# A change to a kernel

A Trainium2 kernel in raw Bass. Each change is traced through the code before it is run; then its result is given, and at the end why.

## The inputs

From the reference program:

~~~python
kernel_name = 'mk_xattn_ffn_d1_seqx_r4_10a197'
~~~

The reference program's inputs, by name, type and shape:

~~~text
x: float32 [16, 112, 256]
ctx_1024: float32 [16, 375, 256]
L0_xattn_w_sim: float32 [768]
L0_xattn_b_sim: float32 [1]
L0_xattn_W_qv: float32 [1024, 256]
L0_xattn_b_qv: float32 [256]
L0_ffn_ln1_w: float32 [4, 256]
L0_ffn_ln2_w: float32 [4, 256]
L0_ffn_wq: float32 [4, 256, 1024]
L0_ffn_wk: float32 [4, 256, 256]
L0_ffn_wv: float32 [4, 256, 256]
L0_ffn_wo: float32 [4, 1024, 256]
L0_ffn_wr: float32 [4, 256, 8]
L0_ffn_wg: float32 [4, 8, 256, 512]
L0_ffn_wu: float32 [4, 8, 256, 512]
L0_ffn_wd: float32 [4, 8, 512, 256]
~~~

## The kernel

This version passes the check below. Parts that the changes do not touch are left out, as marked.

~~~python
from contextlib import ExitStack
import concourse.bass as bass
from concourse import mybir
ALU = mybir.AluOpType
ACT = mybir.ActivationFunctionType
AX_X = mybir.AxisListType.X
F32 = mybir.dt.float32
BF16 = mybir.dt.bfloat16
U32 = mybir.dt.uint32
I32 = mybir.dt.int32
B, S, D = 16, 112, 256
CTX = 375
CR = 125
CB = CTX // CR
L, NH, NKV, HD = 4, 16, 4, 64
# ... lines 16 to 19 left out
PB = 2
NP = B // PB
# ... lines 22 to 45 left out
C_ID, C_H = 0, 128
# ... lines 47 to 93 left out
        self.engine, self.sem, self.base, self.n = engine, sem, base, 0
# ... lines 95 to 98 left out
def xattn_ffn(nc, x, ctx_1024, w_sim, b_sim, W_qv, b_qv, ln1_w, ln2_w, wq, wk, wv, wo, wr, wg, wu, wd, const, out):
    with ExitStack() as stack:
# ... lines 101 to 112 left out
        at = [0]
# ... lines 114 to 134 left out
        batt_top, batt_neg, batt_sum, batt_rec = (part(NP, 2) for _ in range(4))
# ... lines 136 to 155 left out
        prob = parena[0:S, :].rearrange("q (n k) -> q n k", n=NH)
# ... lines 157 to 173 left out
        ident = cst[:, C_ID:C_ID + 128]
# ... lines 175 to 186 left out
        at[0] = 0
# ... lines 188 to 218 left out
        ps = stack.enter_context(nc.psum_tensor("ps", [128, 8, 512], F32))
# ... lines 220 to 240 left out
        p_v, p_qk, p_sc, p_pt, p_ot, p_wo, p_t2, p_lg, p_t1, p_rt = (sem(n) for n in (
            "p_v", "p_qk", "p_sc", "p_pt", "p_ot", "p_wo", "p_t2", "p_lg", "p_t1", "p_rt"))
        a_v, a_exp, a_pt, a_ot, a_sq1, a_xn1, a_t1, a_sq2, a_t2, a_rt = (sem(n) for n in (
            "a_v", "a_exp", "a_pt", "a_ot", "a_sq1", "a_xn1", "a_t1", "a_sq2", "a_t2", "a_rt"))
        a_rank = sem("a_rank")
        d_rope, d_max, d_norm, d_wo, d_lg, d_x, d_yr, d_oh, d_rt, d_pos, d_te, d_out, d_gate = (sem(n) for n in (
            "d_rope", "d_max", "d_norm", "d_wo", "d_lg", "d_x", "d_yr", "d_oh", "d_rt", "d_pos", "d_te", "d_out", "d_gate"))
# ... lines 248 to 269 left out
        def _(sp):
# ... lines 271 to 332 left out
            def layer_io(l, last):
# ... lines 334 to 336 left out
                if not last:
                    sp.wait_ge(p_sc, l * 32 + 4 * (NP - 2) + 4)
# ... lines 339 to 381 left out
                if not last:
                    sp.wait_ge(p_v, l * NP + NP)
# ... lines 384 to 419 left out
        def _(pool):
# ... lines 421 to 487 left out
            def attention(l):
                for b in range(B):
                    g, odd = b // 2, b % 2
                    if odd and g + 2 < NP:
# ... lines 492 to 496 left out
                    if g + 1 < NP:
                        for m in (2, 3, 4) if odd else (1,):
# ... lines 499 to 595 left out
        def _(pe):
            pe.wait_ge(ld_const, 16)
            def turn(b):
                pe.wait_ge(ld_dec[b % DECS], (b // DECS + 1) * 16)
                for k in range(KD):
                    for c in range(CB):
                        last = pe.transpose(ps[:, k, c * CR:c * CR + CR],
                                            dec[b % DECS][:, c, :].rearrange("p (m k) -> p k m", k=KD)[:, k], ident[0:CR, 0:CR])
                    last.then_inc(xT_done, 1)
                pe.wait_ge(enc_ready, b + 1)
                for k in range(KD):
                    last = pe.transpose(ps[:, 2, k * S:k * S + S],
                                        enc[:, b, :].rearrange("p (m k) -> p k m", k=KD)[:, k], ident[0:S, 0:S])
# ... lines 609 to 617 left out
            def batt_rows(m):
                pe.wait_ge(max_ready, 4 * m + 4)
                return pe.transpose(ps[0:2, 4, BT_ROW:BT_ROW + S], simmax[:, 2 * m:2 * m + 2], ident[0:S, 0:S])
            def batt_columns(m):
# ... lines 622 to 624 left out
                return pe.transpose(ps[0:S, 4, BT_COL:BT_COL + 2], batt_row, ident[0:2, 0:2])
# ... lines 626 to 633 left out
            def turn_attn(b):
                pe.wait_ge(attn_ready, b + 1)
                for c in range(CB):
                    last = pe.transpose(ps[0:CR, 4, c * S:c * S + S], attn[b % 2][:, c * CR:c * CR + CR], ident[0:S, 0:S])
# ... lines 638 to 648 left out
            def project(b, half):
                if half == 0:
                    if b == 0:
                        pe.wait_ge(ld_wq, 32)
                    else:
                        pe.wait_ge(r_ready, b)
                    pe.wait_ge(eh_ready, b + 1)
                else:
                    pe.wait_ge(wm_ready, b + 1)
                pieces = [(hqT[:, b % 4, k, :], wqv[:, 2 + k, :]) for k in range(KD)]
                pieces += [(ehT[:, b % 4, k, :], wqv[:, 4 + k, :]) for k in range(KD)]
                pieces += [(encT[:, b % 8, k, :], wmix[:, b % 2, k, :]) for k in range(KD)]
                for c in range(3 * half, 3 * half + 3):
                    last = pe.matmul(ps[0:S, 6, 0:D], pieces[c][0], pieces[c][1], start=(c == 0), stop=(c == 5))
                if half:
                    last.then_inc(p_done, 1)
            def norm_turn(l, g, k, bank, at):
                if k == 0:
                    pe.wait_ge(a_xn1, l * B + 2 * g + 2)
                for u in range(2):
                    last = pe.transpose(ps[:, bank, at + u * S:at + u * S + S],
                                        xn1[:, u, :].rearrange("p (m k) -> p k m", k=KD)[:, k], ident[0:S, 0:S])
                last.then_inc(p_t1, 1)
            def heads_of(l, g, m, bank):
                for x in range(2):
                    n = 2 * m + x
                    for k in range(KD):
                        last = pe.matmul(ps[:, bank, x * TN:x * TN + TN], wqk_s[:, k, n, :], xnT[:, g % 2, k, :],
                                         start=(k == 0), stop=(k == KD - 1))
                last.then_inc(p_qk, 1)
            def values(l, g, bank):
                for u in range(2):
                    for k in range(KD):
                        last = pe.matmul(ps[0:S, bank, u * D:u * D + NKV * HD], xnT[:, g % 2, k, u * S:u * S + S],
                                         wv_s[:, k, :], start=(k == 0), stop=(k == KD - 1))
                last.then_inc(p_v, 1)
            def score_out(b, p, j):
                return ps[0:S, score_bank(b, p) + j, 0:GN].rearrange("q (h k) -> q h k", h=4)
            def causal(b, p):
                for part, k0, k1 in ((0, 0, 64), (1, 64, S)):
                    for j in range(2):
                        js = slice(64 * j, 64 * j + 64)
                        pe.matmul(score_out(b, p, j)[:, :, k0:k1], causal_b[js, part, :],
                                  bc(rows_b[js, part, k0:k1], 1, [64, 4, k1 - k0]), start=(part == 0), stop=False)
            def products(l, b, p):
                g, u = b // 2, b % 2
                if p == 0:
                    pe.wait_ge(d_rope, l * 40 + g * LOADS + 1)
                pe.wait_ge(g_rope, l * 32 + g * 4 + 2 * p + 2)
                for i in range(4):
                    for j in range(2):
                        js = slice(64 * j, 64 * j + 64)
                        last = pe.matmul(score_out(b, p, j)[:, i, :], qT[g % 2][js, 4 * p + i, u * S:u * S + S],
                                         keys[g % 2][js, p, u * S:u * S + S], start=False, stop=(i == 3))
                last.then_inc(p_sc, 1)
            def scores(l, b, p):
# ... lines 705 to 719 stand in the diff
                        pe.wait_ge(d_lg, l * B + b)
                    for unit in range(4):
                        p, j = unit // 2, unit % 2
                        pe.wait_ge(a_pt, l * 64 + b * 4 + 2 * p + 2)
                        last = pe.matmul(ps[64 * j:64 * j + 64, 6 + p, 0:GN], v_s[:, b % 4, unit * HD:unit * HD + HD],
                                         probT[:, unit, :], start=True, stop=True)
                        if j == 1:
                            last.then_inc(p_ot, 1)
                def turn_x(b):
                    pe.wait_ge(d_wo, l * B + b + 1)
                    for k in range(KD):
                        last = pe.transpose(ps[:, 7, k * S:k * S + S],
                                            x_sb[:, b, 0:D].rearrange("p (m k) -> p k m", k=KD)[:, k], ident[0:S, 0:S])
                    last.then_inc(p_t2, 1)
                def route_logits(b):
                    pe.wait_ge(a_t2, l * B + b + 1)
                    for k in range(KD):
                        last = pe.matmul(ps[0:S, 7, TN:TN + E], x2T[:, k, :], wr_l[:, k, :],
                                         start=(k == 0), stop=(k == KD - 1))
                    last.then_inc(p_lg, 1)
                def out_project(b, p):
                    pe.wait_ge(a_ot, l * 32 + 2 * b + p + 1)
                    for i in range(4):
                        last = pe.matmul(ps[0:S, 6, 0:D], oT[:, p, i * S:i * S + S], wo_s[:, 4 * p + i, :],
                                         start=(p == 0 and i == 0), stop=(p == 1 and i == 3))
                    if p:
                        last.then_inc(p_wo, 1)
                def count_rows(h, bank):
                    pe.wait_ge(d_oh, l * NPART + h + 1)
                    N = (PARTS[h][1] - PARTS[h][0]) * TOPK
                    out_w = (N + 1) * E
                    hot = oh_b[h][:, :, :].rearrange("p a e -> p (a e)")
                    pe.matmul(ps[0:S, bank, RANKS:RANKS + out_w], ones_b[:, :], hot[:, 0:out_w], start=True, stop=False)
                    for n in range(2, N + 1):
                        pe.matmul(ps[0:S, bank, RANKS + n * E:RANKS + out_w], ones_b[:, :], hot[:, E:E + out_w - n * E],
                                  start=False, stop=False)
                    pe.matmul(ps[0:S, bank, RANKS:RANKS + out_w], low_b[:, :], hot[:, E:E + out_w], start=False, stop=True).then_inc(p_rt, 1)
                wr_l = wr_s[:, bass.ds(l, 1), :, :].rearrange("p a k e -> p (a k) e")
                def turn_tile(T, u, n, bank=5, at=0):
                    if isinstance(T, int) and WHOLE <= T < WHOLE + 2:
                        pe.wait_ge(ld_late[u], (l + 1) * 16)
                    else:
                        late_one = 0 if isinstance(T, int) and T < WHOLE else 1
                        pe.wait_ge(ld_xe[u], (l * (TILES[u] - 1) - late_one) * 16 + n * 16)
                    if not (isinstance(T, int) and T < 2):
                        pe.wait_ge(m_xT, l * NT + T)
                    for k in range(KD):
                        last = pe.transpose(ps[:, bank, at + k * SLOT:at + k * SLOT + SLOT],
                                            xe[u][:, 0:D].rearrange("p (m k) -> p k m", k=KD)[:, k], ident)
                    last.then_inc(m_tx, 1)
                def up(T, u, e, w, bank, done):
                    for k in range(KD):
                        last = pe.matmul(ps[:, bank, :], xeT[u][:, k, :], w[:, bass.ds(e * 1024 + k * 512, 512)],
                                         start=(k == 0), stop=(k == KD - 1))
                    last.then_inc(done, 1)
                def turn_hidden(T):
                    n = l * (EARLY + 1) + min(T, EARLY)
                    pe.wait_ge(m_h, l * NT + T + 1)
                    if T:
                        pe.wait_ge(m_hT, n)
                    for c in range(4):
                        last = pe.transpose(ps[:, 4, c * SLOT:c * SLOT + SLOT],
                                            hid.rearrange("p (h m w) -> p h w m", h=2, w=2)[:, c // 2, c % 2], ident)
                    last.then_inc(m_th, 1)
                def down(T, u, n, e):
                    if n is None:
                        pe.wait_ge(m_hT, l * (EARLY + 1) + min(T, EARLY) + 1)
                        rows = hidT
                    else:
                        pe.wait_ge(ld_hid[u], l * HID * 16 + n * 16)
                        rows = hidG[u].rearrange("p (h t w) -> p h w t", h=2, w=2)
                    if not (isinstance(T, int) and T == 0):
                        pe.wait_ge(m_y, l * NT + T)
                    for c in range(4):
                        chunk = rows[:, c, :] if n is None else rows[:, c // 2, c % 2, :]
                        last = pe.matmul(ps[:, 6, u * D:u * D + D], chunk, wd_s[:, bass.ds(e * 1024 + c * D, D)],
                                         start=(c == 0), stop=(c == 3))
                    last.then_inc(m_dn, 1)
                def expert_of(T):
                    return pe.value_load(tile_e[0:1, bass.ds(T, 1)], min_val=0, max_val=E - 1)
                def early_turns(T):
                    n = l + 1
                    if T == AHEAD + 3:
                        pe.wait_ge(d_rt, (l + 1) * (NPART - 1))
                        for k in range(KD):
                            norm_turn(n, 0, k, 7, k * TN)
                    if T == AHEAD + 7:
                        norm_turn(n, 1, 0, 5, 256)
                    if T == AHEAD + 8:
                        pe.wait_ge(a_t1, n * B + 3)
                        norm_turn(n, 1, 1, 5, 256)
                def early_heads(T):
                    n, m = l + 1, T - AHEAD - 3
                    if m == 0:
                        pe.wait_ge(aw_ready, n + 1)
                        pe.wait_ge(a_t1, n * B + 2)
                    if 0 < m < LOADS:
                        pe.wait_ge(d_rope, n * 40 + m)
                    if 0 <= m < LOADS:
                        heads_of(n, 0, m, 7)
                def iteration(b):
                    g, odd = b // 2, b % 2
                    more = g + 1 < NP
                    if b:
                        if odd and more and b > 1:
                            pe.wait_ge(d_rope, l * 40 + (g + 1) * LOADS + 1)
                        if not odd:
                            pe.wait_ge(d_rope, l * 40 + g * LOADS + LOADS - 1)
                        if b == B - 1:
                            pe.wait_ge(m_xT, l * NT + 2)
                        together = not odd and b != B - 2
                        causal(b, 0)
                        if not together:
                            products(l, b, 0)
                        if b == B - 2:
                            out_project(b - 1, 0)
                        if odd and more:
                            pe.wait_ge(d_rope, l * 40 + (g + 1) * LOADS + 2)
                        if not odd:
                            pe.wait_ge(d_rope, l * 40 + g * LOADS + LOADS)
                        if b == RANK_STEP + 1:
                            pe.wait_ge(a_rank, l + 1)
                        if b == MID_STEP + 1:
                            pe.wait_ge(d_rt, l * (NPART - 1) + 1)
                        causal(b, 1)
                        if together:
                            products(l, b, 0)
                        products(l, b, 1)
                        if b == 1:
                            pe.wait_ge(ld_wo, (l + 1) * 16 * 4)
                        if b == B - 1:
                            pe.wait_ge(ld_mw, (l + 1) * 16 * 3 * E)
                            pe.wait_ge(d_te, l * 2 + 1)
                            e0, e1 = expert_of(0), expert_of(1)
                        if b != B - 2:
                            out_project(b - 1, 0)
                        out_project(b - 1, 1)
                    if b == 0:
                        pe.wait_ge(ld_wv, (l + 1) * 16)
                        values(l, 0, 7)
                        pe.wait_ge(a_exp, l * 32 + 1)
                        pe.wait_ge(a_t1, l * B + 4)
                        heads_of(l, 1, 0, 2)
                    else:
                        pe.wait_ge(a_exp, l * 32 + 2 * b + 1)
                        if not odd:
                            values(l, g, 0)
                        elif more:
                            heads_of(l, g + 1, 2, 0)
# ... lines 869 to 875 stand in the diff
                        if not odd:
                            pe.wait_ge(a_exp, l * 32 + 2 * b + 1)
                            pe.wait_ge(a_t1, l * B + 2 * (g + 1) + 2)
                        heads_of(l, g + 1, 3 if odd else 0 if b else 1, 1 if b else 3)
                    elif odd:
                        up(0, 0, e0, wu_s, 1, m_u)
# ... lines 882 to 889 stand in the diff
                        pe.wait_ge(a_exp, l * 32 + 2 * b + 2)
                        if b:
                            heads_of(l, g + 1, 4 if odd else 1, 2)
                    else:
                        pe.wait_ge(a_exp, l * 32 + 2 * b + 2)
                        if odd:
                            up(1, 1, e1, wg_s, 2, m_g)
                    if b == RANK_STEP:
                        count_rows(0, 3)
                    if b == B - 2:
                        for T in range(2):
                            turn_tile(T, T, 1, 1, T * KD * SLOT)
                    if b == 0:
                        pe.wait_ge(moe_done, l + 1)
                    if not odd:
                        pe.wait_ge(a_v, l * NP + g + 1)
                    if odd and g + 2 < NP:
                        pe.wait_ge(a_pt, l * 64 + b * 4 + 3)
                        for k in range(KD):
                            norm_turn(l, g + 2, k, 4, k * TN)
                    weigh(b)
                def tile(T, u, n, first=False, early=False, end=False, count=False):
                    e = expert_of(T)
                    if not first:
                        pe.wait_ge(m_xT, l * NT + T + 1)
                        pe.wait_ge(m_h, l * NT + T - 1)
                        up(T, u, e, wg_s, 2 * u, m_g)
                        if isinstance(T, int) and T <= EARLY:
                            turn_hidden(T - 1)
                        if isinstance(T, int) and T == EARLY + 1:
                            turn_tile(T + 1, 1 - u, n)
                    if count:
                        pe.wait_ge(d_lg, (l + 1) * B)
                        count_rows(2, 7)
                    if early:
                        early_turns(T)
                    up(T, u, e, wu_s, 2 * u + 1, m_u)
                    if first:
                        turn_x(B - 1)
                    if not end and not (isinstance(T, int) and T == EARLY + 1):
                        turn_tile(T + 1, 1 - u, n)
                    if early:
                        early_heads(T)
                    if early and end:
                        pe.wait_ge(m_h, l * NT + NT - 1)
                        scores(l + 1, 0, 0)
                    if isinstance(T, int) and T <= EARLY:
                        down(T - 1, 1 - u, None, expert_of(T - 1))
                    elif not (isinstance(T, int) and T == EARLY + 1):
                        down(T - 2, u, n - 1 - u - EARLY // 2, expert_of(T - 2))
                    if first:
                        route_logits(B - 1)
                def pair(i):
                    tile(i * 2, 0, i + 1)
                    tile(i * 2 + 1, 1, i + 2)
                for b in range(B):
                    iteration(b)
                turn_hidden(0)
                for p in range(2):
                    out_project(B - 1, p)
                tile(1, 1, 2, first=True)
                tile(2, 0, 2, count=True)
                tile(3, 1, 3)
                for i in range(2, WHOLE // 2):
# ... lines 954 to 966 left out
            for i in range(-2, B):
# ... lines 968 to 989 left out
                if i >= HEAD_STEP:
                    if i > HEAD_STEP:
                        pe.wait_ge(d_rope, i - HEAD_STEP)
                    heads_of(0, 0, i - HEAD_STEP, 7)
                if i >= 0:
                    attend(i)
            contexts(NP - 1).then_inc(aT_done, 1)
            for half in range(2):
                project(B - 3, half)
# ... lines 999 to 1003 left out
            for half in range(2):
                project(B - 2, half)
            pe.wait_ge(d_rope, LOADS)
            scores(0, 0, 1)
            for half in range(2):
                project(B - 1, half)
# ... lines 1010 to 1013 left out
        def _(act):
# ... lines 1015 to 1063 left out
            def norm_in(l, g):
                act.wait_ge(g_r1, l * NP + g + 1)
# ... lines 1066 to 1074 left out
            def copy_values(l, g, bank):
                act.wait_ge(p_v, l * NP + g + 1)
                c = g % 2 * 2
                act.activation(v_s[:, c:c + 2, :], ps[0:S, bank, :].rearrange("p (u n) -> p u n", u=2), ACT.Copy).then_inc(a_v, 1)
            def exponents(l, b, p, n0=0, n1=8):
                act.wait_ge(d_max, l * 32 + 2 * b + p + 1)
                for n in range(8 * p + n0, 8 * p + n1):
                    bank, h = n // 4 + score_bank(b, p) - 2 * p, n % 4
                    last = act.activation(prob[:, n, :], ps[0:S, bank, h * S:h * S + S], ACT.Exp,
                                          bias=nmax[:, b % 2, n:n + 1], accum_out=rsum[:, b % 2, n:n + 1])
                if n1 == 8:
                    last.then_inc(a_exp, 1)
            def layer(l, last_layer):
                def copy_probs(b, unit):
                    act.wait_ge(p_pt, l * 64 + b * 4 + unit + 1)
                    act.activation(probT[:, unit, :], ps[0:S, 4 + unit % 2, 0:GN], ACT.Copy).then_inc(a_pt, 1)
# ... lines 1091 to 1093 left out
                def square_out(b):
                    act.wait_ge(d_wo, l * B + b + 1)
                    if b:
                        act.wait_ge(a_sq2, l * B + b)
                    act.activation(xsq[:, 1, :], x_sb[:, b, 0:D], ACT.Square, scale=1.0 / 16,
                                   accum_out=ms2[:, b:b + 1]).then_inc(a_sq2, 1)
                def copy_out(b):
                    act.wait_ge(p_t2, l * B + b + 1)
                    alone(act)
                    for k in range(KD):
                        last = act.activation(x2T[:, k, :], ps[:, 7, k * S:k * S + S], ACT.Copy,
                                              scale=ln2T[:, bass.ds(l, 1), k])
                    last.then_inc(a_t2, 1)
                def copy_ranks():
                    N = PARTS[0][1] * TOPK
                    act.wait_ge(p_rt, l * NPART + 1)
                    act.activation(rank_all[:, 0:(N + 1) * E], ps[0:S, 3, RANKS:RANKS + (N + 1) * E], ACT.Copy).then_inc(a_rank, 1)
                def gate_exponents(h):
                    act.wait_ge(d_gate, l * NPART + h + 1)
                    n = PARTS[h][1] - PARTS[h][0]
                    act.activation(gate[:, 1, 0:n], gate[:, 0, 0:n], ACT.Exp).then_inc(a_rt, 1)
                def copy_tile(T, u, bank=5, at=0):
                    act.wait_ge(m_tx, l * NT + T + 1)
                    alone(act)
                    for k in range(KD):
                        last = act.activation(xeT[u][:, k, :], ps[:, bank, at + k * SLOT:at + k * SLOT + SLOT], ACT.Copy,
                                              scale=ln2T[:, bass.ds(l, 1), k])
                    last.then_inc(m_xT, 1)
                def tanh(T, u):
                    act.wait_ge(m_g, l * NT + T + 1)
                    act.wait_ge(m_r, l * NT + T + 1)
                    if not (isinstance(T, int) and T == 0):
                        act.wait_ge(m_h, l * NT + T)
                    act.activation(th, ps[:, 2 * u, :], ACT.Tanh, scale=er[:, u, 0:1]).then_inc(m_tanh, 1)
                def copy_hidden(T):
                    act.wait_ge(m_th, l * (EARLY + 1) + min(T, EARLY) + 1)
                    if T:
                        act.wait_ge(m_dn, l * NT + (T if T < EARLY else T - 1))
                    act.activation(hidT, ps[:, 4, :].rearrange("p (c t) -> p c t", c=4), ACT.Copy).then_inc(m_hT, 1)
                def iteration(b):
                    g, odd = b // 2, b % 2
                    if b:
                        copy_outputs(b - 1, 0)
                        copy_outputs(b - 1, 1)
                    if not odd and 0 < g < NP - 1:
                        for k in range(KD):
                            copy_in(l, g + 1, k, 4, k * TN)
                    if b + LEAD - 1 < B:
                        square_in(l, b + LEAD - 1)
                    if b:
                        exponents(l, b, 0)
                        exponents(l, b, 1)
                    else:
                        for u in range(2):
                            act.wait_ge(st_ye[u], l * 16 * TILES[u] + 16)
                    if not odd and b != B - 2:
                        copy_values(l, g, 0 if b else 7)
                    copy_probs(b, 0)
                    copy_probs(b, 1)
                    if b:
                        copy_out(b - 1)
                    if b == B - 2:
                        copy_values(l, g, 0)
                    if odd and g + 2 < NP:
                        norm_in(l, g + 2)
                    copy_probs(b, 2)
                    copy_probs(b, 3)
                    if b == B - 2:
                        act.wait_ge(m_tx, l * NT + 2)
                        copy_tile(0, 0, 1)
                        copy_tile(1, 1, 1, KD * SLOT)
                    if b == B - 1:
                        tanh(0, 0)
                    if b:
                        square_out(b - 1)
                    if b == RANK_STEP:
                        copy_ranks()
                    if b == RANK_STEP + 1:
                        gate_exponents(0)
                    if b == MID_STEP + 1:
                        gate_exponents(1)
                def early(T, place):
                    n, at = l + 1, T - AHEAD
                    if place == 0:
                        if at == 2:
                            square_in(n, 1)
                        if at == 3:
                            for k in range(KD):
                                copy_in(n, 0, k, 7, k * TN)
                    else:
                        if at == 1:
                            square_in(n, 0)
                        if at == 2:
                            norm_in(n, 0)
                        if at == 3:
                            square_in(n, 2)
                        if at == 4:
                            square_in(n, 3)
                        if at == 5:
                            norm_in(n, 1)
                        if at == 7:
                            copy_in(n, 1, 0, 5, 256, 1)
                        if at == 8:
                            copy_in(n, 1, 1, 5, 256)
                def tile(T, u, first=False, ahead=False, end=False):
                    tanh(T, u)
                    if first:
                        copy_out(B - 1)
                        square_out(B - 1)
                    elif isinstance(T, int) and T <= EARLY:
                        copy_hidden(T - 1)
                    if ahead:
                        early(T, 0)
                    if not end:
                        copy_tile(T + 1, 1 - u)
                    if ahead:
                        early(T, 1)
                for b in range(B):
                    iteration(b)
                copy_outputs(B - 1, 0)
                copy_outputs(B - 1, 1)
                copy_hidden(0)
                tile(1, 1, first=True)
                tile(2, 0)
                tile(3, 1)
                gate_exponents(2)
                for T in range(4, EARLY + 2):
                    tile(T, T % 2)
                with act.Fori(EARLY // 2 + 1, AHEAD // 2) as i:
                    tile(i * 2, 0)
                    tile(i * 2 + 1, 1)
                for T in range(AHEAD, NT):
                    tile(T, T % 2, ahead=not last_layer, end=(T == NT - 1))
                copy_hidden(NT - 1)
# ... lines 1228 to 1232 left out
            for i in range(-4, B):
# ... lines 1234 to 1241 left out
                if i >= 0:
# ... lines 1243 to 1245 left out
                    elif i:
# ... lines 1247 to 1276 left out
            copy_contexts(NP - 1)
# ... lines 1278 to 1287 left out
        def _(dve):
# ... lines 1289 to 1364 left out
            def rotate(step, l, g, m, bank, between=None):
                dve.wait_ge(p_qk, l * 40 + g * LOADS + m + 1)
                out_c = k_flat[g % 2] if m == 0 else q_flat[g % 2][:, (m - 1) * GN:m * GN]
                def tokens(t):
                    return t.rearrange("p (b t) -> p b t", b=GB)
                cos, sin = (C_QCOS, C_QSIN) if m else (C_COS, C_SIN)
                if m == 0 and not (isinstance(l, int) and l == 0 and g == 0):
                    dve.wait_ge(g_rope, l * 32 + g * 4)
                if m == 2:
                    dve.wait_ge(d_rope, l * 40 + g * LOADS + 1)
                if m > 2:
                    dve.wait_ge(g_rope, l * 32 + g * 4 + m - 2)
                alone(dve)
                dve.stream_shuffle(rope[m % 2][:, :], ps[:, bank, 0:GN], [(i + 16) % 32 for i in range(32)]).then_inc(step.sem, 1)
                step.n += 1
                dve.tensor_tensor(tokens(out_c), tokens(ps[:, bank, 0:GN]), bc(cst[:, cos:cos + S], 1, [128, GB, S]), ALU.mult)
                dve.wait_ge(step.sem, step.base + step.n)
                ins = dve.tensor_tensor(tokens(rope[m % 2][:, :]), tokens(rope[m % 2][:, :]),
                                        bc(cst[:, sin:sin + S], 1, [128, GB, S]), ALU.mult)
                if m == 0:
                    if between and g > 1:
                        ins.then_inc(step.sem, 1)
                        step.n += 1
                        between(2 * g - 3)
                        dve.wait_ge(step.sem, step.base + step.n)
                    else:
                        step(ins)
                    ins = dve.tensor_tensor(out_c, out_c, rope[0][:, :], ALU.add)
                ins.then_inc(d_rope, 1)
# ... lines 1394 to 1398 left out
            def layer(l, last_layer):
                step = Steps(dve, dv, DVE_LEAD + (DVE_FIRST + (l - 1) * DVE_LAYER if l else 0))
                def scale_probs(b, p):
                    dve.wait_ge(a_exp, l * 32 + 2 * b + p + 1)
                    hs = slice(8 * p, 8 * p + 8)
                    step(dve.reciprocal(rrec[:, hs], rsum[:, b % 2, hs]))
                    dve.tensor_tensor(prob[:, hs, :], prob[:, hs, :], bc(rrec[:, hs], 2, [S, 8, S]),
                                      ALU.mult).then_inc(d_norm, 1)
# ... lines 1407 to 1537 left out
                    far = jump_all[:, 0:N * E].rearrange("p (a e) -> p a e", e=E)
                    step(dve.tensor_tensor(far, rank, spread(limit[:, :], N), ALU.is_ge))
                    step(dve.tensor_tensor(far, far, spread(jump[:, :], N), ALU.mult))
                    step(dve.tensor_tensor(rank, rank, far, ALU.add))
                    step(dve.tensor_tensor(rank, rank, spread(base[:, :], N), ALU.add))
                    places(2, rank)
                def experts_of_later():
                    T = NK - WHOLE
                    step(dve.tensor_tensor(tef[:, :, :], bc(ends[0:1, :, :].rearrange("p a e -> p (a e)"), 1, [1, T, NPART * E]),
                                           bc(cst[0:1, C_T + WHOLE:C_T + NK], 2, [1, T, NPART * E]), ALU.is_le))
                    step(dve.tensor_reduce(tes[:, :], tef[:, :, :], AX_X, ALU.add))
                    for h in range(1, NPART):
                        step(dve.tensor_scalar(tew[:, h - 1, :], tes[:, :], float(h * E), float(E), ALU.is_ge, ALU.mult))
                    for h in range(1, NPART):
                        step(dve.tensor_tensor(tes[:, :], tes[:, :], tew[:, h - 1, :], ALU.subtract))
                    dve.tensor_scalar(tile_e[:, WHOLE + E:NT], tes[:, :], float(E - 1), None, ALU.min).then_inc(d_te, 1)
                def places(h, rank):
                    b0, b1 = PARTS[h]
                    N = (b1 - b0) * TOPK
                    hot = hot_all[:, 0:N * E].rearrange("p (a e) -> p a e", e=E)
                    y, x = (t[:, b0:b1, :].rearrange("p b k -> p (b k)") for t in (pos, pos_x))
                    step(dve.tensor_tensor(rank, rank, hot, ALU.mult))
                    step(dve.tensor_reduce(posf[:, 0:N], rank, AX_X, ALU.add))
                    step(dve.tensor_copy(y, posf[:, 0:N]))
                    step(dve.tensor_scalar(posn[:, 0:N], y, SLOT - 1, None, ALU.bitwise_and))
                    step(dve.tensor_scalar(posn[:, 0:N], posn[:, 0:N], 2.0, float((NT - 1) * SLOT), ALU.mult, ALU.add))
                    dve.tensor_tensor(x, posn[:, 0:N], y, ALU.subtract).then_inc(d_pos, 1)
                def gates(h):
                    b0, b1 = PARTS[h]
                    n, hs = b1 - b0, slice(b0, b1)
                    dve.wait_ge(a_rt, l * NPART + h + 1)
                    step(dve.tensor_scalar(gate[:, 0, 0:n], gate[:, 1, 0:n], 1.0, None, ALU.add))
                    step(dve.reciprocal(wts[:, hs, 0], gate[:, 0, 0:n]))
                    step(dve.tensor_tensor(wts[:, hs, 1], wts[:, hs, 0], gate[:, 1, 0:n], ALU.mult))
                for b in range(B):
                    g, odd = b // 2, b % 2
                    if b:
                        maxima(l, b, 0)
                        if l and b + LEAD < B:
                            rows_in(step, l, b + LEAD)
                        if b == MID_STEP:
                            gates(0)
                            choose(1)
                        maxima(l, b, 1)
                    if b == RANK_STEP:
                        choose(0)
                    if b == RANK_STEP + 1:
                        starts_of_first()
                        place_first(0)
                    if b == RANK_STEP + 2:
                        place_first(3)
                    if b == RANK_STEP + 3:
                        experts_of_first()
                    if b == MID_STEP + 1:
                        tiles_of_middle()
                    scale_probs(b, 0)
                    if l and b == 0:
                        rows_in(step, l, LEAD)
                    if b:
                        add_attention(b - 1)
                    if b == RANK_STEP + 1:
                        place_first(1)
                    scale_probs(b, 1)
                    if b == RANK_STEP:
                        factors(0)
                    if b == MID_STEP + 1:
                        factors(1)
                        copy_factors(0, 0)
                        place_middle()
                    if g + 1 < NP:
                        if odd:
                            rotate(step, l, g + 1, 2, 0)
                        else:
                            rotate(step, l, g + 1, 0, 1 if b else 2, between=take_logits)
                    if b and (odd or g + 1 == NP):
                        take_logits(b - 1)
                    if g + 1 < NP:
                        if odd:
                            rotate(step, l, g + 1, 3, 1)
                        else:
                            rotate(step, l, g + 1, 1, 2 if b else 3)
                    if odd and g + 1 < NP:
                        rotate(step, l, g + 1, 4, 2)
                    if b:
                        top_two(b - 1)
                    if l == 0 and b == 0:
                        dve.wait_ge(x_ready, B)
                        dve.sem_inc(d_x, B - LEAD)
                        dve.sem_inc(d_yr, B - LEAD)
                    if b == RANK_STEP:
                        tiles_of_first()
                    if b == RANK_STEP + 1:
                        place_first(2)
                    if b == MID_STEP:
                        copy_ranks(1, 3)
                def hidden(T, u):
                    inner = Steps(dve, dm, l * NT + T)
                    dve.wait_ge(m_tanh, l * NT + T + 1)
                    inner(dve.scalar_tensor_tensor(out=th, in0=th, scalar=1.0, in1=ps[:, 2 * u, :], op0=ALU.add, op1=ALU.mult))
                    dve.wait_ge(m_u, l * NT + T + 1)
                    dve.scalar_tensor_tensor(out=hid, in0=th, scalar=er[:, u, 1:2], in1=ps[:, 2 * u + 1, :],
                                             op0=ALU.mult, op1=ALU.mult).then_inc(m_h, 1)
                def blocks(T, u, n):
                    dve.wait_ge(m_h, l * NT + T + 1)
                    if not (isinstance(T, int) and T < EARLY + 2):
                        dve.wait_ge(st_hid[u], l * HID * 64 + n * 64)
                    dve.transpose(hidB[u].rearrange("p (g j w) -> p g w j", g=8, w=2),
                                  hid.rearrange("p (g i w) -> p g w i", g=8, w=2)).then_inc(m_z, 1)
                def copy_result(T, u, n):
                    dve.wait_ge(m_dn, l * NT + T + 1)
                    dve.wait_ge(st_ye[u], l * 16 * TILES[u] + n * 16)
                    dve.tensor_copy(ye[u], ps[:, 6, u * D:u * D + D]).then_inc(m_y, 1)
                def finish(b):
                    combine(step, L, b)
                    step(dve.tensor_scalar(x_sb[:, b, 0:D], x_sb[:, b, 0:D], CLIP, -CLIP, ALU.min, ALU.max))
                    if b % GB == 0:
                        dve.wait_ge(ld_res, 16 * (b // GB + 1))
                    dve.tensor_tensor(x_sb[:, b, 0:D], x_sb[:, b, 0:D], res_l[:, b, :], ALU.add).then_inc(d_out, 1)
                def early(T):
                    n, at = l + 1, T - AHEAD
                    if 3 <= at < 3 + LOADS:
                        rotate(step, n, 0, at - 3, 7)
                    if at < LEAD:
                        rows_in(step, n, at)
                def tile(T, u, n, first=False, count=False):
                    hidden(T, u)
                    copy_factors(T + 1, 1 - u)
                    if not (isinstance(T, int) and T < EARLY):
                        blocks(T, u, n - u - EARLY // 2)
                    if first:
                        take_logits(B - 1)
                        top_two(B - 1)
                        choose(2)
                    if count:
                        copy_ranks(2, 7)
                        tiles_of_last()
                    if isinstance(T, int) and T <= EARLY:
                        copy_result(T - 1, 1 - u, n)
                    elif not (isinstance(T, int) and T == EARLY + 1):
                        copy_result(T - 2, u, n - u)
                def pair(i):
                    tile(i * 2, 0, i)
                    tile(i * 2 + 1, 1, i + 1)
# ... lines 1681 to 1729 left out
            for i in range(-4, B):
# ... lines 1731 to 1756 left out
                if i >= HEAD_STEP:
                    rotate(turns, 0, 0, i - HEAD_STEP, 7)
# ... lines 1759 to 1804 left out
~~~

## The check

Each version is built for the chip and then run in the instruction-level simulator with its race detector on. The run must end, and the outputs must be finite and agree with the reference within bounds. A version can fail by a data race, a semaphore race, a deadlock, NaN or inf, wrong values, a read of memory that it has not written, or a refusal by the build. The simulator fills memory that was never written with NaN and refuses most reads of bytes that still belong to an earlier tile.

## Change 1, to the kernel above

~~~diff
--- before.py
+++ after.py
@@ -705,15 +705,17 @@
                 causal(b, p)
                 products(l, b, p)
             def layer(l, last_layer):
-                def turn_probs(b, unit):
-                    p, j = unit // 2, unit % 2
-                    if j == 0:
-                        pe.wait_ge(d_norm, l * 32 + 2 * b + p + 1)
-                    if unit >= 2:
-                        pe.wait_ge(a_pt, l * 64 + b * 4 + unit - 1)
+                def turn_probs(b, p):
+                    pe.wait_ge(d_norm, l * 32 + 2 * b + p + 1)
+                    if p:
+                        pe.wait_ge(a_pt, l * 64 + b * 4 + 2)
                     for i in range(4):
-                        last = pe.transpose(ps[0:S, 4 + j, i * S:i * S + S], prob[:, p * 8 + j * 4 + i, :], ident[0:S, 0:S])
-                    last.then_inc(p_pt, 1)
+                        for half, j in ((0, 0), (1, 1), (1, 0), (0, 1)):
+                            q0, q1 = (64, S) if half else (0, 64)
+                            last = pe.transpose(ps[0:S, 4 + j, i * S + q0:i * S + q1],
+                                                prob[q0:q1, p * 8 + j * 4 + i, :], ident[q0:q1, q0:q1])
+                            if i == 3 and (half, j) in ((1, 0), (0, 1)):
+                                last.then_inc(p_pt, 1)
                 def weigh(b):
                     if b:
                         pe.wait_ge(d_wo, l * B + b)
@@ -869,7 +871,6 @@
                         else:
                             up(0, 0, e0, wg_s, 0, m_g)
                     turn_probs(b, 0)
-                    turn_probs(b, 1)
                     if b:
                         turn_x(b - 1)
                     if more:
@@ -882,8 +883,7 @@
                     if b == MID_STEP:
                         pe.wait_ge(a_exp, l * 32 + 2 * b + 2)
                         count_rows(1, 3)
-                    turn_probs(b, 2)
-                    turn_probs(b, 3)
+                    turn_probs(b, 1)
                     if b:
                         route_logits(b - 1)
                     if more:
~~~

### Trace

1. Hunks in order.
   - Hunk 1 redefines `turn_probs(b, unit)` as `turn_probs(b, p)`. One call now covers units 2p and 2p+1. It touches PSUM banks 4 and 5, `prob`, `ident`, and semaphores `d_norm`, `a_pt`, `p_pt`. Each full-height transpose (rows 0:112) becomes two, over rows 0:64 and 64:112, in the order (half, j) = (0,0), (1,1), (1,0), (0,1).
   - Hunk 2 removes the second call in `iteration`. `turn_probs(b, 0)` now covers units 0 and 1.
   - Hunk 3 replaces the calls for units 2 and 3 by `turn_probs(b, 1)`.

2. Count of `p_pt`. The old form gave one increment per unit, four per b. In the new form, `if i == 3 and (half, j) in ((1, 0), (0, 1))` fires twice per call, and two calls per b give four. ACT waits `p_pt >= l * 64 + b * 4 + unit + 1`. For l=0, b=0 the values are 1 and 2 from the first call, 3 and 4 from the second. For b=7 they are 29 to 32, and for b=15 they are 61 to 64. Layer 1 starts at 64. The totals agree.

3. Does each increment mean that its bank is complete? At i=3 the order is bank 4 rows 0:64, bank 5 rows 64:112, bank 4 rows 64:112 (first increment), bank 5 rows 0:64 (second increment). At the first increment bank 4 has all eight writes issued before or at it. At the second, bank 5 has all eight. The Trainium skill's TensorE page states that matmuls complete in program order, concurrent row tiles included, so an increment on the last one covers the earlier ones. ACT copies unit 0 from bank 4 after the first increment, and PE then writes only bank 5. No cross-engine conflict arises there.

4. Waits on reuse. The old unit 2 waited `a_pt >= base + 1` and unit 3 waited `base + 2`. The new p=1 call waits `base + 2` before touching either bank. ACT raises it in `copy_probs(b, 0)` and `copy_probs(b, 1)`, which need only `p_pt` base+1 and base+2 from the first call. For b=0, l=0: PE posts 1 and 2, ACT posts `a_pt` 1 and 2, and PE goes on. At b=15, l=0 the wait is 62 and the same chain meets it. Waiting for both copies before unit 2 adds no cycle, since PE owes ACT nothing between those copies.

5. `d_norm`. The old waits at j=0 were `l * 32 + 2 * b + p + 1`, and the new one is the same number, once per call. `scale_probs(b, p)` posts one per half of the heads, and `prob[:, p * 8 + j * 4 + i, :]` lies inside `8p..8p+7` for j in 0..1. The `prob` read is covered. The removed calls take no other wait with them.

6. Values. `prob[0:64, n, :]` is [64, 112]; against `ident[0:64, 0:64]` it gives [112, 64], placed at columns i*112 to i*112+64. `prob[64:112, n, :]` is [48, 112]; against `ident[64:112, 64:112]`, a 48x48 identity, it gives [112, 48] at columns i*112+64 to i*112+112. Together they fill 112 columns per head and 448 for four heads, which is 1792 of the bank's 2048 bytes. For p=1, j=1, i=3 the head index is 15. The column ranges are disjoint.

7. Operand legality. Both inputs start at partition 0 or both at partition 64, and both are legal row starts. `products` already slices 64:128 for its operands. The output starts at partition 0 with 112 columns of the array. Nothing is refused here. A transpose overwrites its own outputs and nothing accumulates, so cleared bits in bank 4 or 5 cost nothing.

8. Which row tiles do the writes come from? Rows 0:64 use the lower two row groups and rows 64:112 the upper two. They are different row tiles of one tiling mode. For i=0:
   - (0,0): lower tile into bank 4.
   - (1,1): upper tile into bank 5.
   - (1,0): upper tile into bank 4.
   - (0,1): lower tile into bank 5.
   For i=1, (0,0) again writes bank 4 from the lower tile. Both banks are written by both row tiles, all on partitions 0:112, so on the same quadrants.

9. Does queue order suffice between them? The Trainium skill's PSUM page says that different row tiles may not access one bank at the same time, that the ISA cannot restrict it, and that software must synchronise. It reports `PSUM_COLLISION` or silently wrong sums for two such writes. Disjoint columns do not help, because the rule goes by bank and quadrant. Between (0,0) and (1,0) there is no semaphore wait: the only waits stand above the `for i` loop, and the only increments are at i=3 and are consumed by ACT.

10. Does the interleaved order close the gap? Adjacent pairs either change bank or keep the row tile: (0,0)/(1,1) change bank, (1,1)/(1,0) share the upper tile, (1,0)/(0,1) change bank, (0,1)/next (0,0) share the lower tile. That would need (0,0) to be out of bank 4 before (1,0) enters it. (1,1) starts about 4 ns after (0,0) and streams 48 columns against 64. At 2.4 GHz that is 20 ns, so streaming could end near 24 ns, against 26.7 ns for (0,0). In-order completion pushes (1,1)'s end behind (0,0)'s end, but a following matmul in the upper tile can start before the preceding one drains. In-order start and end of matmuls does not state that (0,0) has finished before (1,0) starts. The separation is a matter of timing, with no wait behind it.

11. Comparison with the other row-split code. `causal` and `products` use `js = slice(64 * j, 64 * j + 64)` with `score_out(b, p, j)` in bank `score_bank + j`, so each row half keeps its own bank. `weigh` splits output partitions (column tiles), where sharing a bank is allowed. The new code is the only printed place where two row halves feed one bank with nothing between them.

12. Other neighbours. `turn_x` goes to bank 7 with full rows. `norm_turn` into bank 4 waits `a_pt ... + 3`, so the copy of unit 2 has ended. `weigh` writes bank 6 or 7. These stay ordered.

13. Weighing. Counts, waits, shapes and values all close. The remaining fault is two row tiles writing banks 4 and 5 unordered, met at the first `turn_probs(0, 0)`. Whether the detector judges it by ordering or by overlap in simulated time decides the residue, since the chosen order narrows the overlap. The forecast is a PSUM bank conflict between the two halves of a transpose.

Verdict before the run: it fails with a data race (chance of passing: 30 in 100).

### Result

The version failed with a data race.

~~~text
PsumBankConflict: PSUM bank conflict (core 0): PE WRITE(ps) and the earlier PE WRITE(ps) both use PSUM bank 4, partitions 0-31, and nothing orders them: the earlier instruction is PE instruction #509 and engine PE is only synchronized with PE instructions through #500. PSUM collision: two Tensor Engine matmuls from different row tiles (stationary operands at SBUF partitions 0 and 64, tiling mode 64x128) write the same PSUM bank quadrant (partitions 0-111 and 0-111) without ordering. The PE array runs different row tiles of one tiling mode concurrently; on trn2 this is NRT error 1004 (PSUM_COLLISION) at 4 or more fp32 columns per matmul and silently wrong sums at 1-2 columns.
Prior Instruction I-3741 :  PE Matmult wait:S[d_norm]>=1 out=[dt.float32@ps_set+2048:[[4096, 112], [1, 64]]] in=[dt.float32@cst_set:[[1387, 64], [1, 64]], dt.float32@parena_set:[[1792, 64], [1, 112]]] start_tensor_calc=True stop_tensor_calc=True is_transpose=True tile_size=(64, 128) tile_position=(0, 0) 
Current Instruction I-3743 :  PE Matmult out=[dt.float32@ps_set+2112:[[4096, 112], [1, 48]]] in=[dt.float32@cst_set+88832:[[1387, 48], [1, 48]], dt.float32@parena_set+114688:[[1792, 48], [1, 112]]] start_tensor_calc=True stop_tensor_calc=True is_transpose=True tile_size=(64, 128) tile_position=(64, 0) 
~~~

## Trying a fix

Steps 8 to 10 found this: instruction I-3741 is (0,0), from partition 0 into bank 4, and I-3743 is (1,0), from partition 64 into bank 4; PE is synchronized only through #500. A repair must give each row half its own bank, in `turn_probs` and `copy_probs`.

~~~diff
--- before.py
+++ after.py
@@ -710,10 +710,11 @@
                     if p:
                         pe.wait_ge(a_pt, l * 64 + b * 4 + 2)
-                    for i in range(4):
-                        for half, j in ((0, 0), (1, 1), (1, 0), (0, 1)):
+                    for i in range(8):
+                        for half in range(2):
                             q0, q1 = (64, S) if half else (0, 64)
-                            last = pe.transpose(ps[0:S, 4 + j, i * S + q0:i * S + q1],
-                                                prob[q0:q1, p * 8 + j * 4 + i, :], ident[q0:q1, q0:q1])
-                            if i == 3 and (half, j) in ((1, 0), (0, 1)):
+                            w = q1 - q0
+                            last = pe.transpose(ps[0:S, 4 + half, i * w:i * w + w],
+                                                prob[q0:q1, p * 8 + i, :], ident[q0:q1, q0:q1])
+                            if i == 7:
                                 last.then_inc(p_pt, 1)
                 def weigh(b):
@@ -1088,5 +1089,10 @@
                 def copy_probs(b, unit):
                     act.wait_ge(p_pt, l * 64 + b * 4 + unit + 1)
-                    act.activation(probT[:, unit, :], ps[0:S, 4 + unit % 2, 0:GN], ACT.Copy).then_inc(a_pt, 1)
+                    p, half = unit // 2, unit % 2
+                    q0, q1 = (64, S) if half else (0, 64)
+                    flat = probT[:, 2 * p:2 * p + 2, :].rearrange("q u t -> q (u t)")
+                    act.activation(flat.rearrange("q (n t) -> q n t", n=8)[:, :, q0:q1],
+                                   ps[0:S, 4 + half, 0:8 * (q1 - q0)].rearrange("q (n t) -> q n t", n=8),
+                                   ACT.Copy).then_inc(a_pt, 1)
                 def copy_outputs(b, p):
                     act.wait_ge(p_ot, l * 32 + 2 * b + p + 1)
~~~

Bank 4 now takes only lower-half writes, 8 * 64 = 512 columns, exactly one bank; bank 5 takes only upper-half writes, 384 columns. Each last write still posts `p_pt`, each copy still posts `a_pt`, and `weigh` waits for both copies of a pair. The main new risk is the two-unit view of `probT`, whose definition is left out: it must be contiguous. Hidden use of bank 4 columns 448:512 is a smaller risk. Chance of passing: 86 in 100.

The patched version passed the check.

The run confirms that bank 4 for lower halves and bank 5 for upper halves passes, and that the `probT` view, a guess at left-out lines, builds; it was not run on a chip. The patch cures the fault and keeps the row split, giving up the alternation of halves within a bank. "must give each row half its own bank" is too strong: a semaphore wait would also order them. "Bank 4 now takes only lower-half writes" holds inside `turn_probs`; `norm_turn(l, g + 2, k, 4, k * TN)` writes it at full height.

## Why change 1 failed

The rule that decides the case is in the message and in the Trainium skill's PSUM page: two row tiles of one tiling mode may not write one bank × quadrant without synchronisation, and queue order is not enough. Before the change each transpose over `ident[0:S, 0:S]` took all the rows from one row position, so no second row tile met it in its bank.

The pattern is a chip hazard too: the page reports error 1004 at 4 or more columns, and these writes have 64 and 48. Whether this spacing overlaps on a chip is not run.

The trace in hindsight. Steps 8 and 9 decided it, and both hold; the pair of step 9, (0,0) and (1,0) in bank 4, is the pair printed, and the wait `S[d_norm]>=1` places it in the first `turn_probs(0, 0)`, as step 13 says. The counts of steps 2 and 4 recount correctly: 1 to 4 at b=0, 29 to 32 at b=7, 61 to 64 at b=15, and `a_pt` 62 at b=15. Step 10 rested on estimated timing. The result settles step 13's doubt as far as this: the interleaving does not satisfy the check. It does not settle whether the two writes overlap on a chip. The patched version keeps those counts while each bank of `turn_probs` takes one row tile.

To carry over. When a transpose or matmul is split along its input partitions, list the row tile, tiling mode and PSUM bank of every piece, and require a semaphore wait or an explicit drain, a separate bank or a separate quadrant wherever two row tiles of one tiling mode meet in one bank and quadrant. Alternating the issue order between banks is no substitute.
